# A change to a kernel

A Trainium2 kernel in raw Bass. Each change is traced through the code before it is run; then its result is given, and at the end why.

## The inputs

From the reference program:

~~~python
kernel_name = 'mk_flamingo_gated_d4_seqx_r8_8a6472'
~~~

The reference program's inputs, by name, type and shape:

~~~text
x: float32 [4, 512, 128]
ctx_1024: float32 [4, 77, 128]
mask_BxSxS2_bk0: bool [4, 512, 77]
mask_Bx1x1xS2_bf1: bool [4, 1, 1, 77]
g_xattn: float32 [4]
g_ffn: float32 [4]
L0_xattn_Wq: float32 [128, 128]
L0_xattn_bq: float32 [128]
L0_xattn_Wk: float32 [128, 128]
L0_xattn_bk: float32 [128]
L0_xattn_Wv: float32 [128, 128]
L0_xattn_bv: float32 [128]
L0_xattn_Wo: float32 [128, 128]
L0_xattn_bo: float32 [128]
L0_ffn_router_w: float32 [128, 8]
L0_ffn_router_b: float32 [8]
L0_ffn_expert_w: float32 [8, 128, 128]
L0_ffn_expert_b: float32 [8, 128]
L1_xattn_Wq: float32 [128, 128]
L1_xattn_Wk: float32 [128, 128]
L1_xattn_Wv: float32 [128, 128]
L1_xattn_gq: float32 [128]
L1_xattn_bq: float32 [128]
L1_xattn_gk: float32 [128]
L1_xattn_bk: float32 [128]
L1_xattn_gv: float32 [128]
L1_xattn_bv: float32 [128]
L1_ffn_gate_w: float32 [8, 128]
L1_ffn_wg: float32 [8, 512, 128]
L1_ffn_bg: float32 [8, 512]
L1_ffn_wi: float32 [8, 512, 128]
L1_ffn_bi: float32 [8, 512]
L1_ffn_wo: float32 [8, 128, 512]
L1_ffn_bo: float32 [8, 128]
L2_xattn_Wq: float32 [128, 1024]
L2_xattn_bq: float32 [1024]
L2_xattn_Wk: float32 [128, 1024]
L2_xattn_bk: float32 [1024]
L2_xattn_Wv: float32 [128, 1024]
L2_xattn_bv: float32 [1024]
L2_xattn_Wo: float32 [1024, 128]
L2_xattn_bo: float32 [128]
L2_ffn_g1: float32 [128]
L2_ffn_Wq: float32 [128, 128]
L2_ffn_Wdkv: float32 [128, 64]
L2_ffn_Wuk: float32 [64, 128]
L2_ffn_Wuv: float32 [64, 128]
L2_ffn_Wo: float32 [128, 128]
L2_ffn_g2: float32 [128]
L2_ffn_gate_w: float32 [128, 8]
L2_ffn_w1: float32 [8, 128, 256]
L2_ffn_w2: float32 [8, 256, 128]
L3_xattn_w_q: float32 [128, 128]
L3_xattn_b_q: float32 [128]
L3_xattn_w_k: float32 [128, 128]
L3_xattn_b_k: float32 [128]
L3_xattn_w_v: float32 [128, 128]
L3_xattn_b_v: float32 [128]
L3_xattn_w_o: float32 [128, 128]
L3_xattn_b_o: float32 [128]
L3_ffn_Wp1: float32 [128, 128]
L3_ffn_bp1: float32 [128]
L3_ffn_Wp2: float32 [128, 8]
L3_ffn_bp2: float32 [8]
L3_ffn_W1: float32 [8, 128, 256]
L3_ffn_b1: float32 [8, 256]
L3_ffn_W2: float32 [8, 256, 128]
L3_ffn_b2: float32 [8, 128]
L3_ffn_Wo: float32 [128, 128]
L3_ffn_bo: float32 [128]
~~~

## The kernel

This version passes the check below. Parts that the changes do not touch are left out, as marked.

~~~python
import numpy as np
import concourse.bass as bass
from concourse import mybir
from contextlib import ExitStack
F32 = mybir.dt.float32
BF16 = mybir.dt.bfloat16
F16 = mybir.dt.float16
I32 = mybir.dt.int32
U8 = mybir.dt.uint8
ALU = mybir.AluOpType
ACT = mybir.ActivationFunctionType
AX = mybir.AxisListType
B, S, D = 4, 512, 128
# ... lines 14 to 16 left out
P = 128
TB = S // P
# ... lines 19 to 31 left out
HALF = 4
# ... lines 33 to 35 left out
SEL = HID2 + J2 + J2 * D + 1
# ... lines 37 to 49 left out
X0, F0, X1, F1, X2, MLA, MOE, X3, F3 = range(9)
KV1 = 2
ROUNDS = {X0: 1, F0: 1, X1: 2, F1: 1, X2: 1, MLA: 2, MOE: 1, X3: 1, F3: 1}
TURNED = {X0: 1, F0: 1, X1: 2, F1: 1, X2: 1, MLA: 1, MOE: 0, X3: 1, F3: 1}
def before(table, s, kv):
    return sum(B * table[i] for i in range(s)) + (kv if s > X1 else 0)
ROUND0 = {s: before(ROUNDS, s, KV1) + (KV1 if s == X1 else 0) for s in range(9)}
TURN0 = {s: before(TURNED, s, 1) + (1 if s == X1 else 0) + (B - 1 if s == X0 else 0) for s in range(9)}
X_NEW = {X0: NT, F0: NT, X1: NT, F1: 2 * B, X2: NT, MLA: B, MOE: NT * E, X3: NT, F3: B}
XNEW0 = {s: 2 + sum(X_NEW[i] for i in range(s)) for s in range(10)}
LAYER = {X0: 0, X1: 1, X2: 2, X3: 3}
KV_PS0 = {X0: 0, X1: 2, X2: 3, X3: 3 + H}
KV_SB0 = {X0: 0, X3: 3}
FOLD = {X0: 0, X3: 1}
KEYED = {X0: 0, X1: 1, X3: 2}
SHARES = [(h, r, min(KEYS, r + P - (h * KEYS + r) % P)) for h in range(H)
          for r in (0, P - h * KEYS % P) if r < KEYS]
E0_LINKS = NT * (HALF - 1)
WARM = {MLA: 8, F3: 6}
FOLDS = 3 * H
BY_DVE = FOLDS // 3
EARLY = 3
HALVES = 2 * B
PARTS = 5
# ... lines 74 to 79 stand in the diff
RINGS = 3
HOLD = 4
SIGNS = 96
STACK = PIECES * PIECES * HD
# ... lines 84 to 86 left out
HELD = ((0, 0), (0, 1), (1, 1), (1, 2), (2, 3))
VWIDE = 2 * len(HELD) + 1
VCOLS = TB * VROW + 2 * (16 - VE)
def extra(k):
    for name, every, offset, first, count in (("keys", 16, -20, 1, B), ("queries", 16, -18, 1, B), ("values", 16, -6, 0, B),
                                              ("turn", 4, -3, 0, QUADS), ("out", 8, 15, 0, UNITS),
# ... lines 93 to 132 left out
class Chain:
    def __init__(self, eng, sem, base=0):
        self.eng, self.sem, self.base, self.k = eng, sem, base, 0
    def link(self, ins):
        self.k += 1
        ins.then_inc(self.sem, 1)
        self.eng.wait_ge(self.sem, self.base + self.k)
GROUPS = {
    "a": [("ident", P), ("hm", H), ("hg", H // RG), ("hk", len(HELD)), ("desc", E), ("gates", 8), ("ctxT", CK),
          ("0wq", D), ("0wk", D), ("0wv", D), ("0wo", D), ("0b", 3), ("0bo", D)],
    "k": [("1wq", D), ("1wkv", 2 * D), ("1gb", 4), ("1gv", 2 * D)],
# ... lines 144 to 148 left out
    "e": [("3wq", D), ("3wk", D), ("3wv", D), ("3wo", D), ("3b", 3), ("3bo", D), ("rot", P),
# ... lines 150 to 161 left out
def build(nc, x_in, packed, w_ffn1, w_moe, w_mla, split2, w_ffn3, rope, mask1, mask3, normed1, sums1, out):
    ctx = ExitStack()
    with ctx:
# ... lines 165 to 169 left out
        def w(name, rows=P):
            a, n = PLACE[name]
            return W[0:rows, a:a + n]
        x = sb("x", [P, NT, D])
        FT = sb("FT", [P, B * S])
# ... lines 175 to 180 left out
        VW = sb("VW", [P, B, NC, D])
        VBD = sb("VBD", [P, HK])
        att = sb("att", [P, 4, HK])
        PT = sb("PT", [P, 2, NC, P])
        C = sb("C", [P, B * HK])
        U = sb("U", [P, E * EXPERT])
# ... lines 187 to 223 left out
        xT_at = (xnT_s[:, :], q1_s[:, :])
# ... lines 225 to 229 left out
        cosT = U[:, 11264:11264 + S]
        sinT = U[:, 11264 + S:11264 + 2 * S]
# ... lines 232 to 240 left out
        xn3_at = (xn_s, PT[:, 1, 4:8, :], VW[:, B - 1, 0:4, :], VW[:, B - 1, 4:8, :])
# ... lines 242 to 266 left out
        rope_a, rope_b = PT[:, 0, 4:8, :].rearrange("p c n -> p (c n)"), PT[:, 1, 0:4, :].rearrange("p c n -> p (c n)")
# ... lines 268 to 309 left out
        ps = ctx.enter_context(nc.psum_tensor("ps", [P, 8, BANK], F32))
# ... lines 311 to 316 left out
        s_stats, s_aggr, s_ve, s_rstd, s_xn = map(sem, ("stats_done", "aggregated", "var_eps", "rstd_done", "normed"))
        turned, turned_sb = sem("turned"), sem("turned_copied")
# ... lines 319 to 323 left out
        q_ps, q_sb = sem("q_ps"), sem("q_sb")
        side_ps, side_sb, offset_set = sem("side_ps"), sem("side_sb"), sem("offset_set")
        rot_ps, roped = sem("rot_ps"), sem("roped")
        y_set, tables_set, scratch = sem("y_set"), sem("tables_set"), sem("scratch")
        kv_ps, kv_sb, kv_chain = sem("kv_ps"), sem("kv_sb"), sem("kv_chain")
        kbd, vbd, vw_ps, vw_sb, vw_bo = map(sem, ("kbd_done", "vbd_done", "vw_ps", "vw_sb", "vw_bo"))
# ... lines 330 to 343 left out
        e0_ps, e0_scaled, e0_added, e0_pair, e0_half, dve_chain = map(
            sem, ("e0_ps", "e0_scaled", "e0_added", "e0_pair", "e0_half", "dve_chain"))
# ... lines 346 to 365 left out
        def wait(eng, sm, value):
            if isinstance(value, int) and value <= 0:
                return
            eng.wait_ge(sm, value)
# ... lines 370 to 375 left out
        def cols(b, n=S):
            return bass.ds(b * n, n)
# ... lines 378 to 491 left out
        def _(pe):
            mm = pe.matmul
            ident = w("ident")
# ... lines 495 to 499 left out
            def turn(nth, rounds, s=None, b=0, bank=7):
                pe.wait_ge(s_xn, TB * rounds)
                two = s is not None and turn_bank(s, 1) != 7
                pe.wait_ge(turned_sb, nth if two else nth + 1)
# ... lines 504 to 508 left out
                t.then_inc(turned, 1)
            def prepare(s, after):
                starts(pe, s)
                ahead = 1 if turn_bank(s, 1) != 7 else 0
                if s in WARM:
                    pe.wait_ge(turned_sb, TURN0[s] + 1)
                    keep_warm(WARM[s])
                for b in range(B + ahead):
                    if b < B:
                        if b == 0 and ahead:
                            pe.wait_ge(turned_sb, TURN0[s] + 1)
# ... lines 520 to 522 left out
            def turned_copied(s, b):
                pe.wait_ge(turned_sb, TURN0[s] + b + 2)
# ... lines 525 to 530 left out
            def turn_weights(n):
                pe.wait_ge(w_ready, n + 1)
                pe.transpose(ps[:, 2, 0:P], w_all[:, :, :].rearrange("p t e -> p (t e)"), ident).then_inc(wT_ps, 1)
# ... lines 534 to 539 left out
            def fold_values(s, wo, b):
                n = FOLD[s] * B + b
                pe.wait_ge(vbd, n + 1)
                pe.wait_ge(vw_sb, n + (3 if s == X0 else 1))
# ... lines 544 to 550 left out
            def keys_values(s, part=None):
                if s in (X0, X3):
# ... lines 553 to 561 left out
                    if part == 2:
                        pe.wait_ge(kv_sb, KV_SB0[s] + 1)
                        mm(ps[:, 2, 0:CK], w("rot"), k3_s, start=True, stop=True).then_inc(kv_ps, 1)
                elif s == X1:
# ... lines 566 to 570 left out
                    mm(ps[:, 0, 0:D], minus_half[:, 0:1].to_broadcast([P, P]), w("1wq"), start=True, stop=True).then_inc(kv_ps, 1)
                else:
# ... lines 573 to 586 left out
                    for b in range(B):
                        if b >= 2:
                            pe.wait_ge(fold_act, FOLDS - BY_DVE + b - 1)
                        for c in range(NC):
                            m = P if c < NC - 1 else LAST
                            k = 3 * (b % 2) + c // 4
                            t = pe.transpose(ps[0:m, k, (c % 4) * D:(c % 4 + 1) * D], VWT[:, b, c * P:c * P + m],
                                             ident)
                        t.then_inc(fold_ps, 1)
            def cross(s):
# ... lines 597 to 617 left out
                def turn_probs(t):
                    pe.wait_ge(probs, t.n + n0 + 3)
                    if isinstance(t.n, int) and t.n == 0 and s in FOLD:
                        pe.wait_ge(vw_sb, (FOLD[s] + 1) * B + 1)
                    if s == X1 and t.n == 0:
                        pe.wait_ge(turned_sb, TURN0[X1] + 2 * B + 1)
                    for k in range(3):
# ... lines 625 to 627 left out
                        for c in range(4 * k, min(4 * k + 4, NC)):
                            m = P if c < NC - 1 else LAST
                            q = pe.transpose(ps[0:m, (3 if s == X2 else 4) + k, (c % 4) * P:(c % 4 + 1) * P],
                                             att[:, 2 + t.slot(2), c * P:c * P + m], ident)
# ... lines 632 to 656 left out
            def head_values():
                pe.wait_ge(extra_read, read("route", B - 1))
                pe.wait_ge(tables_set, 6)
                pe.wait_ge(kv_chain, 5)
                for j, (a, m) in enumerate(PART):
                    for b in range(B):
                        t = mm(ps[0:m, (3, 6, 7)[j], b * P:(b + 1) * P], ctx3[:, b, :, :].rearrange("p i k -> p (i k)")[:, a % 231:a % 231 + m],
                               w("3wv"), start=True, stop=True)
                    t.then_inc(vw_ps, 1)
                for b in range(B):
                    for j, (a, m) in enumerate(PART):
                        at = (3 * b + j) * 32
                        mm(ps[0:m, 2, at:at + 32], seen3[:, b, :, :].rearrange("p i k -> p (i k)")[:, a % 231:a % 231 + m],
                           even[:, :], start=True, stop=True)
                to = ps[:, 2, 3 * P:4 * P]
                mm(to, w("3b")[:, 2:3].to_broadcast([P, P]), w("3wo"), start=True, stop=False)
                mm(to, ident, w("3bo"), start=False, stop=True).then_inc(vw_ps, 1)
            def headwise(s, wo):
                n0, m0 = tiles_before(s), 0
                def score(t):
                    pe.wait_ge(shifted, n0 + t + 1)
                    if t % TB == 0:
                        pe.wait_ge(roped, t // TB + 1)
                    for g in range(RG):
                        rows = slice(32 * g, 32 * g + 32)
                        m = mm(ps[:, g, 0:GK], FT[rows, t * P:(t + 1) * P], KBG[rows, t // TB, :], start=True, stop=True)
# ... lines 683 to 686 left out
                def turn_exp(t, parts):
                    pe.wait_ge(expd, n0 + t + 3)
                    for j in parts:
                        a, m = PART[j]
                        pe.wait_ge(probsT, 3 * (n0 + t) + j + 1)
                        for g in range(RG):
                            q = pe.transpose(ps[0:m, 4 + j, g * P:(g + 1) * P],
                                             att[:, 2 + t % 2, g * GK + a:g * GK + a + m], ident)
                        q.then_inc(probsT_ps, 1)
                def weigh(t):
                    wait(pe, cross_taken, m0 + t)
# ... lines 698 to 704 left out
                                   start=False, stop=(j == 2))
                    q.then_inc(attn_out, 1)
                pe.wait_ge(kbd, KEYED[s] + 1)
                for k in range(NT + 3):
# ... lines 709 to 714 stand in the diff
                    if 0 <= k - 3 < NT:
                        output(k - 3)
                    if 0 <= k - 2 < NT:
                        turn_exp(k - 2, (1, 2))
# ... lines 719 to 724 stand in the diff
                x0 = XNEW0[MOE]
                def up(c, u):
                    e, j = divmod(u, J2)
                    pe.wait_ge(silu, c * units + UNIT0 + u - 1)
                    mm(ps[:, u % 2, :], W1M[:, e, j * P:(j + 1) * P], FT[:, cols(c)], start=True, stop=True)\
                        .then_inc(up_ps, 1)
                def down(c, u):
                    e, j = divmod(u, J2)
                    pe.wait_ge(silu, c * units + UNIT0 + u + 1)
# ... lines 734 to 739 left out
                for c in range(B):
                    pe.wait_ge(extra_read, read("rows", c))
                    up(c, 0)
                    for u in range(1, units):
                        up(c, u)
                        down(c, u - 1)
                        if c == 0 and u == 1:
                            keys_values(X3, 2)
                        if c == 0 and u == 2:
                            beside("route", B - 2)
                        if c == 0 and u == 4:
# ... lines 751 to 759 stand in the diff
                for u in us:
                    if u >= 6:
                        pe.wait_ge(ctx_sb, u - 5)
                    c = u // 2
# ... lines 764 to 784 left out
            def routed():
                def turn_rows(j):
# ... lines 787 to 791 left out
                    pe.transpose(ps[:, j % 2, 0:P], picked[:, j % RING, 0:D], ident).then_inc(got_ps, 1)
# ... lines 793 to 826 left out
            def turn_half(h):
                pe.wait_ge(s_xn, 2 * h + 2)
                pe.wait_ge(side_sb, side_turn(h))
                for i in range(2):
                    t = pe.transpose(half_of(h)[:, i * P:(i + 1) * P], xn_s[:, 2 * (h % 2) + i, :], ident)
                t.then_inc(side_ps, 1)
            def query_half(h):
                pe.wait_ge(side_sb, side_query(h))
                mm(half_of(h), w("0wq"), xnT_s[:, h % 2 * 2 * P:(h % 2 + 1) * 2 * P], start=True, stop=True).then_inc(side_ps, 1)
            def fold_piece(p):
                b = 2 + p // PARTS
                pe.wait_ge(vbd, b + 1)
                for i in range(2):
# ... lines 840 to 843 left out
                    if c == 0:
                        t = mm(to, ident, w("0bo"), start=False, stop=True)
# ... lines 846 to 871 left out
            turn(TURN0[X0], ROUND0[X0] + 1, s=X0, b=0)
            turned_copied(X0, 0)
            mm(ps[:, 6, :], w("0wq"), xnT_s[:, :], start=True, stop=True).then_inc(q_ps, 1)
# ... lines 875 to 877 left out
            def experts0(t):
                wait(pe, e0_scaled, t - 1)
                wait(pe, e0_added, t - 1)
# ... lines 881 to 884 left out
            pe.wait_ge(turned_sb, TURN0[F0] + B + 1)
            def turn_context():
                pe.wait_ge(s_xn, TB * (ROUND0[X1] - KV1 + 1))
                for i in range(TB):
                    t = pe.transpose(ps[:, 4, i * KEYS:(i + 1) * KEYS], kv_rows[0][:, i, :], ident[0:KEYS, 0:KEYS])
                t.then_inc(turned, 1)
            pe.wait_ge(consts, 2)
            for t in range(NT):
# ... lines 893 to 899 left out
                elif t == 2:
                    pe.wait_ge(turned_sb, TURN0[X1] + 1)
                    weighted_bias(0)
            def turn_x(b):
                pe.wait_ge(x_new, XNEW0[F0] + TB * (b + 1))
                pe.wait_ge(wb_added, B)
                pe.wait_ge(turned_sb, TURN0[X1] + b)
                for i in range(TB):
                    t = pe.transpose(ps[:, 5 - b % 2, i * P:(i + 1) * P], x[:, b * TB + i, :], ident)
                t.then_inc(turned, 1)
            def q1(b):
# ... lines 911 to 914 left out
                t.then_inc(q_ps, 1)
            def turn_q1(b):
                pe.wait_ge(s_xn, TB * (ROUND0[X1] + 2 * (b + 1)))
                pe.wait_ge(turned_sb, TURN0[X1] + B + b)
                for i in range(TB):
                    t = pe.transpose(ps[:, 5 - b % 2, i * P:(i + 1) * P], xn_at[(TURN0[X1] + B + b) % 2][:, i, :], ident)
                t.then_inc(turned, 1)
# ... lines 922 to 941 left out
            def latents(b):
                turned_copied(MLA, b)
                wait(pe, mla_sb, b)
                mm(ps[0:LAT, 6, :], w("mwd"), FT[:, cols(b)], start=True, stop=True).then_inc(mla_ps, 1)
                if b == 0:
                    pe.wait_ge(ld["moe"], 32)
                    mm(ps[:, 4, :], w_q, FT[:, cols(0)], start=True, stop=True).then_inc(first_ps, 1)
                elif b == 1:
                    mm(ps[:, 5, :], w_uk, c_s[0:LAT, cols(0)], start=True, stop=True).then_inc(first_ps, 1)
# ... lines 951 to 954 left out
            def beside(name, n):
# ... lines 956 to 962 left out
                if name == "keys":
                    t = mm(bank, w_uk, c_s[0:LAT, cols(n)], start=True, stop=True)
                elif name == "queries":
                    t = mm(bank, w_q, FT[:, cols(n)], start=True, stop=True)
# ... lines 967 to 974 left out
                elif name == "out":
                    pe.wait_ge(oT_sb, n + 1)
                    for i in range(TB):
                        t = pe.transpose(bank[:, block_of(i)], oT[:, block_of(i)], ident)
                elif name == "rows":
                    pe.wait_ge(s_xn, TB * (ROUND0[MOE] + n + 1))
                    for i in range(TB):
                        t = pe.transpose(bank[:, block_of(i)], xn_at[n % 2][:, i, :], ident)
                elif name == "route":
                    for i in range(TB):
                        at = n * S + i * P
                        t = mm(bank[:, i * E:(i + 1) * E], FT[:, at:at + P], w("mgw"), start=True, stop=True)
                elif name == "mix":
                    for i in range(TB):
                        t = pe.transpose(bank[:, block_of(i)], o_s[:, n * TB + i, :], ident)
# ... lines 990 to 993 left out
            def score(step, way):
# ... lines 995 to 998 left out
                wait(pe, qk_max, t - RINGS + 1)
                mm(ps[:, 2 * (t % RINGS), 0:(i + 1) * P], queries[0:STACK, n % HOLD, g, i * P:(i + 1) * P],
                   keys[0:STACK, n % HOLD, g, 0:(i + 1) * P], start=True, stop=True).then_inc(qk_ps, 1)
            def score_by_key(step, j):
# ... lines 1003 to 1006 left out
                wait(pe, kq_exp, t - RINGS + 1)
# ... lines 1008 to 1010 left out
            def weigh(n, j):
                u, m = divmod(n, 2)
                b, c = divmod(u, 2)
                if j == 0:
                    if n % 4 == 0:
                        pe.wait_ge(extra_read, read("values", b))
                    if m == 0:
                        wait(pe, oT_sb, u)
# ... lines 1019 to 1026 left out
            for k in STEPS:
# ... lines 1028 to 1042 left out
                if k == 16 * B + 7:
                    keys_values(X3, 0)
                if ahead:
                    score(k + LEAD, 3)
                if now:
# ... lines 1048 to 1082 stand in the diff
            mm(ps[:, 6, 0:B], w("wp1"), FT[:, S - 1:B * S:S], start=True, stop=True).then_inc(pol, 1)
            pe.wait_ge(pol_sb, 1)
            for b in range(B):
                t = mm(ps[:, 7, b * E:(b + 1) * E], hp_s[:, b:b + 1].to_broadcast([P, P]), w("wp2"),
# ... lines 1087 to 1089 left out
            def up3(t):
                pe.wait_ge(sel_done, t.n + 1)
                for f in range(J2):
                    mm(ps[:, 4 * t.slot(2) + f, :], sel[:, t.slot(2), f * P:(f + 1) * P], FT[:, cols(t.n)],
                       start=True, stop=True).then_inc(h3_ps, 1)
            def down3(t):
                wait(pe, r3_sb, t.n)
# ... lines 1097 to 1110 left out
        def _(act):
            go = act.activation
            ident = w("ident")
            act.wait_ge(ld["a"], 16)
            go(tg[:, :], w("gates"), ACT.Tanh).then_inc(tanh_done, 1)
            def turned_copy(s, b, k, copies):
                act.wait_ge(turned, TURN0[s] + k * B + b + 2)
                for dst, scale, bias in copies:
                    if bias is not None:
                        t = go(dst, ps[:, turn_bank(s, b), :], ACT.Identity, scale=scale, bias=bias)
# ... lines 1121 to 1124 left out
                t.then_inc(turned_sb, 1)
# ... lines 1126 to 1131 left out
            def fold_values(s, b):
                n = b + FOLD[s] * B
                act.wait_ge(vw_ps, n + (5 if s == X0 else 3))
                copy_vw(b, fold_bank(s, b)).then_inc(vw_sb, 1)
            def keys_values(s, part=None):
                if s in (X0, X3):
# ... lines 1138 to 1141 left out
                    if part in (0, None):
                        act.wait_ge(kv_ps, KV_PS0[s] + 1)
                        go(k_to, ps[:, k0, 0:CK], ACT.Identity, bias=b_[:, 1:2]).then_inc(kv_sb, 1)
                    if part in (1, None):
                        act.wait_ge(kv_ps, KV_PS0[s] + 2)
                        go(vT_s, ps[:, k0 + 1, 0:CK], ACT.Identity, bias=b_[:, 2:3]).then_inc(kv_sb, 1)
# ... lines 1148 to 1161 left out
            def cross(s, scale):
                n0 = tiles_before(s)
                k0 = 3 if s == X2 else 4
                def stage(t):
                    act.wait_ge(scores, t.n + n0 + 1)
                    q = FT[:, bass.ds(t.n * P, P)]
# ... lines 1168 to 1171 left out
                def exponent(t):
                    if s == X1:
                        act.wait_ge(rowmax, t.n + n0 + 1)
                        act.wait_ge(probsT_ps, t.n * 3 + 3 * n0 + 3)
                        wait(act, recip, t.n + n0 - 1)
                        for h in range(SPLIT, H):
                            keys = slice(h * KEYS, (h + 1) * KEYS)
                            go(att[:, 2 + t.slot(2), keys], att[:, t.slot(2), keys], ACT.Exp,
                               bias=mx[:, t.slot(2), h:h + 1], accum_out=rs[:, t.slot(2), h:h + 1])
# ... lines 1181 to 1197 left out
                def last_queries(t):
                    if isinstance(t.n, int) and t.n == 1:
                        queries1(B - 1)
                        act.wait_ge(turned_sb, TURN0[X1] + 2 * B + 1)
# ... lines 1202 to 1210 left out
            def head_values(n):
                act.wait_ge(vbd, B + 1)
                if n == VWIDE - 1:
                    act.wait_ge(vw_ps, 10)
                    go(bias_h, ps[:, 2, 3 * P:4 * P], ACT.Copy, scale=tg[:, 3:4]).then_inc(vw_sb, 1)
                    return
                (j, i), pair = HELD[n % len(HELD)], n % len(HELD)
                m, mine = PART[j][1], slice(i * HD, (i + 1) * HD)
                if n < len(HELD):
                    act.wait_ge(vw_ps, 7 + j)
                    go(VH[0:m, :, j, :, mine], ps[0:m, (3, 6, 7)[j], :].rearrange("p (b g r) -> p b g r", b=B, g=RG)[:, :, :, mine],
                       ACT.Copy, scale=w("hk", m)[:, pair:pair + 1]).then_inc(vw_sb, 1)
                else:
# ... lines 1224 to 1229 stand in the diff
                    act.wait_ge(shifted, n0 + t + 2)
                    act.wait_ge(probsT_ps, 3 * (n0 + t) + 3)
                    go(att[:, 2 + t % 2, :], att[:, t % 2, :], ACT.Exp, scale=scale).then_inc(expd, 1)
                def take(t):
# ... lines 1234 to 1243 left out
                        go(PH[0:m, RG * j:RG * (j + 1), :].rearrange("p c n -> p (c n)"), ps[0:m, 4 + j, :], ACT.Copy)\
                            .then_inc(probsT, 1)
                for k in range(NT + 3):
                    if k == 2:
# ... lines 1248 to 1253 stand in the diff
                        take(k - 3)
                    if 0 <= k - 2 < NT:
                        copy_turned(k - 2, (1, 2))
            def gate_exp(n, chain, src, dst):
# ... lines 1258 to 1262 left out
            def hidden():
                units = E * J2
                for c in range(B):
                    for u in range(units):
                        act.wait_ge(up_ps, c * units + UNIT0 + u + 1)
                        act.wait_ge(down_ps, c * units + UNIT0 + u + 1)
                        go(hh[:, u % 2, :], ps[:, u % 2, :], ACT.Silu).then_inc(silu, 1)
                        if c == 0 and u == 4:
# ... lines 1271 to 1278 stand in the diff
            def routed():
                def rows(j):
                    act.wait_ge(got_ps, j + 1)
                    if j >= 2:
                        act.wait_ge(gi_ps, 2 * (j - 1))
                    go(pickedT[:, j % 2, :], ps[:, j % 2, 0:P], ACT.Copy).then_inc(got_sb, 1)
                def swish(j):
# ... lines 1286 to 1288 left out
                    for c in range(J1):
# ... lines 1290 to 1292 left out
                        go(sg1[:, k, c * P:(c + 1) * P], ps[:, 2 + 2 * k, c * P:(c + 1) * P], ACT.Silu,
                           bias=chosen1[:, k, at:at + 1]).then_inc(silu1, 1)
# ... lines 1295 to 1311 left out
            def normed_half(h):
                if h == 2:
                    act.wait_ge(offset_set, 2)
                for i in range(2):
                    k = 2 * h + i
                    go(xn_s[:, 2 * (h % 2) + i, :], x[:, k, :], ACT.Identity, scale=rstd[:, k:k + 1],
                       bias=offset[:, k:k + 1]).then_inc(s_xn, 1)
# ... lines 1319 to 1321 left out
            def queries_half(h):
                act.wait_ge(side_ps, side_query(h) + 1)
                go(FT[:, 2 * h * P:2 * (h + 1) * P], half_of(h), ACT.Identity, bias=w("0b")[:, 0:1]).then_inc(side_sb, 1)
# ... lines 1325 to 1363 left out
            act.wait_ge(q_ps, B)
            go(FT[:, cols(0)], ps[:, 6, :], ACT.Identity, bias=w("0b")[:, 0:1]).then_inc(q_sb, 1)
            act.wait_ge(q_sb, B)
            first_cross()
            starts(act, F0)
            for b in range(B):
                turned_copy(F0, b, 0, [(FT[:, cols(b)], None, None)])
                go(VW[:, b, :, :], ident.unsqueeze(1).to_broadcast([P, NC, D]), ACT.Copy, scale=0.0).then_inc(zeros_set, 1)
            gate_exp(0, 3, G[:, 1, :, :], G[:, 2, :, :])
            def scale0(t):
                act.wait_ge(e0_ps, t + 1)
                wait(act, e0_pair, t - 1)
                wait(act, e0_half, t - 1)
# ... lines 1377 to 1380 left out
            def context1():
                act.wait_ge(turned, TURN0[X1] + 1)
                go(kT_s, ps[:, 4, 0:CK], ACT.Identity, scale=w("1gb")[:, 2:3], bias=w("1gb")[:, 3:4])\
                    .then_inc(turned_sb, 1)
# ... lines 1385 to 1392 left out
            def turned_x(b):
                act.wait_ge(turned, TURN0[X1] + b + 2)
                if b >= 2:
                    act.wait_ge(q_ps, B + b - 1)
                go(xT_at[b % 2], ps[:, 5 - b % 2, :], ACT.Copy).then_inc(turned_sb, 1)
            def queries1(b):
                act.wait_ge(turned, TURN0[X1] + B + b + 2)
                go(FT[:, cols(b)], ps[:, 5 - b % 2, :], ACT.Identity, scale=w("1gb")[:, 0:1],
                   bias=w("1gb")[:, 1:2]).then_inc(turned_sb, 1)
            def normed_q1(b):
                nth = TURN0[X1] + B + b
                act.wait_ge(offset_set, 2 * b + 4)
                act.wait_ge(turned, nth)
                for i in range(TB):
                    k = b * TB + i
                    go(xn_at[nth % 2][:, i, :], ps[:, Q1_BANK[b], i * D:(i + 1) * D], ACT.Identity,
                       scale=rstd[:, k:k + 1], bias=offset[:, k:k + 1]).then_inc(s_xn, 2)
# ... lines 1410 to 1413 left out
            act.wait_ge(turned_sb, TURN0[X1] + B + 2)
# ... lines 1415 to 1422 left out
            act.wait_ge(turned_sb, TURN0[X1] + B + 4)
            second_cross()
            starts(act, F1)
            for b in range(B):
                turned_copy(F1, b, 0, [(FT[:, cols(b)], None, None)])
            def take_projected(us):
                for u in us:
                    c = u // 2
                    act.wait_ge(kv_ps, KV_PS0[X2] + u + 1)
                    go((kT2, vT2)[u % 2][c], ps[:, u % 6, 0:CK], ACT.Identity,
                       bias=w("2b")[:, 8 + 8 * (u % 2) + c:9 + 8 * (u % 2) + c]).then_inc(ctx_sb, 1)
# ... lines 1434 to 1445 left out
            for b in range(B):
                turned_copy(X2, b, 0, [(FT[:, cols(b)], None, None)])
            act.wait_ge(turned_sb, TURN0[X2] + B + 1)
# ... lines 1449 to 1451 left out
            for b in range(B):
                turned_copy(MLA, b, 0, [(FT[:, cols(b)], w("mg")[:, 0:1], None)])
                act.wait_ge(mla_ps, b + 1)
                go(c_s[0:LAT, cols(b)], ps[0:LAT, 6, :], ACT.Copy).then_inc(mla_sb, 1)
# ... lines 1456 to 1462 left out
            def beside(name, n):
# ... lines 1464 to 1486 left out
                elif name == "turn":
                    wait(act, neg_set, n)
                    t = go(negT[SIGNS:SIGNS + PIECES * WAYS, :], ps[SIGNS:SIGNS + PIECES * WAYS, 7, :], ACT.Copy)
                elif name == "rows":
                    t = go(FT[:, cols(n)], bank, ACT.Copy, scale=w("mg")[:, 1:2])
# ... lines 1492 to 1494 left out
            def exponent(step, j):
                n, g = divmod(step, WAYS)
                t = WAYS * step + j
                if g == 0 and j == 0:
                    wait(act, pv_ps, n - 1)
# ... lines 1500 to 1502 left out
            for k in STEPS:
                if k >= 13 and (k - 13) % 8 == 0 and (k - 13) // 8 < UNITS:
# ... lines 1505 to 1518 left out
                if k == 60:
                    gate_exp_moe(0)
                if k == 16 * B + 7:
# ... lines 1522 to 1543 stand in the diff
            for b in range(B):
                turned_copy(F3, b, 0, [(FT[:, cols(b)], None, None)])
            act.wait_ge(pol, 1)
            go(hp_s[:, :], ps[:, 6, 0:B], ACT.Gelu, bias=w("bp1")).then_inc(pol_sb, 1)
            def gelu3(t):
                sl = t.slot(2)
                wait(act, r3_ps, t.n - 1)
                for f in range(J2):
                    act.wait_ge(h3_ps, t.n * J2 + f + 1)
                    go(hh3[:, sl, f, :], ps[:, 4 * sl + f, :], ACT.Gelu, bias=sel[:, sl, HID2 + f:HID2 + f + 1])\
                        .then_inc(h3_sb, 1)
            def result3(t):
                act.wait_ge(r3_ps, t.n + 1)
                wait(act, o3_ps, t.n)
                go(r_s[:, :, :].rearrange("p i d -> p (i d)"), ps[:, 2, :], ACT.Identity,
                   bias=sel[:, t.slot(2), SEL - 1:SEL]).then_inc(r3_sb, 1)
            skewed_loop(act, [(result3, 1), (gelu3, 0)], B, 2)
        @block.gpsimd
        def _(pool):
# ... lines 1563 to 1588 left out
            def headwise(s):
                m0 = 0
                pool.wait_ge(vw_sb, VWIDE + 5)
                pool.wait_ge(s_xn, TB * (ROUND0[s] + B))
# ... lines 1593 to 1605 left out
            pool.wait_ge(s_xn, TB)
# ... lines 1607 to 1632 left out
            pool.wait_ge(s_xn, TB * ROUND0[X1])
# ... lines 1634 to 1687 left out
            def split(side, b, ops):
                rest, pieces, chain, flat_set = ((k_rest, k_pieces, k_chain, k_flat), (q_rest, q_pieces, q_chain, q_flat))[side]
                done, spilled = ((k_split, k_spilled), (q_split, q_spilled))[side]
                for op in ops:
                    if op == 0:
                        pool.wait_ge(flat_set, b + 1)
                        wait(pool, spilled, 16 * b)
# ... lines 1695 to 1733 left out
            def spread(n):
                wait(pool, diag_set, WAYS * n - 2)
# ... lines 1736 to 1778 left out
        def _(dve):
# ... lines 1780 to 1800 left out
            def normed(n, n_turn, src, dst, b, rms=None, rows=P, rounds=1):
                dve.wait_ge(s_rstd, n + 1)
                if n_turn is not None:
                    wait(dve, turned, n_turn)
                for i in range(TB):
                    k = b * TB + i
                    if rms is not None:
                        ts(dst(i), src(i), rms[0:rows, k:k + 1], None, ALU.mult).then_inc(s_xn, 1)
                    else:
                        ts(dst(i), src(i), mv[0:rows, k, 0:1], rstd[0:rows, k:k + 1], ALU.subtract, ALU.mult)\
                            .then_inc(s_xn, rounds)
# ... lines 1812 to 1820 left out
            def norm_x(s, first=0):
                moments_of_x(s, first)
                for b in range(B):
# ... lines 1824 to 1826 left out
                    else:
                        normed(ROUND0[s] + b, TURN0[s] + b, rows_of(x, b), xn_of(TURN0[s] + b), b)
            def norm_y(s, n, rms):
                for b in range(B):
                    normed(n + b, TURN0[s] + b, rows_of(y, b), xn_of(TURN0[s] + b), b, rms=rms)
            def row(t, b, i):
                return t[:, tok(b, i), :].rearrange("p t d -> p (t d)")
            def block_keys(s):
                dst = KBG.rearrange("p b (h k) -> p b h k", k=KEYS)
                if s == X1:
                    dve.wait_ge(turned_sb, TURN0[X1] + 1)
# ... lines 1838 to 1910 left out
            def headwise(s):
# ... lines 1912 to 1921 left out
                def divide(t):
                    dve.wait_ge(attn_out, n0 + t + 3)
                    wait(dve, cross_ps, m0 + t - 1)
                    v.reciprocal(over_sum, ps[:, 7, P:2 * P]).then_inc(recip, 1)
                    dve.wait_ge(recip, n0 + t + 1)
                    tt(weighed_h[:, t % 2, :], ps[:, 7, 0:P], over_sum, ALU.mult).then_inc(probs, 1)
                for k in range(NT + 2):
                    if k < NT:
# ... lines 1930 to 1935 stand in the diff
                    if k >= TB * B - B + 2 and k - (NT - TB + 2) < EARLY:
                        b = k - (NT - TB + 2)
                        dve.wait_ge(x_new, XNEW0[s] + (b + 1) * TB)
                        moments(ROUND0[s + 1] + b, rows_of(x, b), b)
            def gate(s, n, base, tanh):
                c = Chain(dve, gate_chain, base)
# ... lines 1942 to 1989 left out
            moe_chain = Chain(dve, gate_chain, TOP1 + TOP2)
# ... lines 1991 to 2027 left out
            def experts():
                units = E * J2
                per = E * TB
                x0 = XNEW0[MOE]
                for c in range(B):
                    for e in range(E):
                        dve.wait_ge(down_ps, c * units + UNIT0 + (e + 1) * J2 + 2)
# ... lines 2035 to 2042 left out
                            beside("route", B - 1)
                            choose_experts(1)
                        if c == 0 and e == 5:
# ... lines 2046 to 2053 stand in the diff
                        if c >= 1 and e == 4:
                            normed_x3(c - 1)
            def mix_and_moments(b):
                xb, yb = x[:, b * TB:(b + 1) * TB, :], y[:, b * TB:(b + 1) * TB, :]
                stt(xb, yb, tg[:, 6:7], xb, ALU.mult, ALU.add).then_inc(x_mixed, 1)
                dve.wait_ge(x_mixed, b + 1)
                moments(ROUND0[X3] + b, rows_of(x, b), b)
# ... lines 2061 to 2066 stand in the diff
                dve.wait_ge(kv_ps, KV_PS0[X3] + 2)
                c = key_chain
                perb = lambda a: a.rearrange("p (b k) -> p b k", k=KEYS)
                table = lambda a: a[:, 0:KEYS].unsqueeze(1).to_broadcast([P, B, KEYS])
                c.link(v.tensor_copy(seen, mask3_u8[:, :]))
                c.link(tt(perb(kA_s), perb(k3_s), table(cosT), ALU.mult))
                c.link(tt(perb(kB_s), perb(ps[:, 2, 0:CK]), table(sinT), ALU.mult))
# ... lines 2074 to 2090 left out
            def dispatch():
                c = Chain(dve, rank_chain)
# ... lines 2093 to 2139 left out
                c = Chain(dve, plan_chain)
# ... lines 2141 to 2204 left out
            v.tensor_copy(identb[:, :], w("ident")).then_inc(bf_done, 1)
# ... lines 2206 to 2218 left out
            dve.wait_ge(kv_sb, KV_SB0[X3])
# ... lines 2220 to 2222 left out
            tt(w("1wq"), means_s, w("1wq"), ALU.add).then_inc(consts, 1)
# ... lines 2224 to 2260 left out
            def moments_of_q1(b):
                dve.wait_ge(q_ps, B + b + 1)
# ... lines 2263 to 2284 left out
            for b in range(B):
                normed(ROUND0[X2] + b, TURN0[X2] + b, rows_of(x, b), xn_of(TURN0[X2] + b), b)
# ... lines 2287 to 2303 left out
            for b in range(B):
                if b + 1 < B:
                    normed(n0 + b + 1, None, rows_of(x, b + 1), rows_of(y, b + 1), b + 1)
                nth = TURN0[MLA] + b
                dve.wait_ge(s_xn, TB * (n0 + min(2 * b + 2, B + b)))
# ... lines 2309 to 2312 left out
            def largest(step, way):
                n, g = divmod(step, WAYS)
                t, i = WAYS * step + way, TB - 1 - way
                if g == 0 and way == 0:
                    wait(dve, nm_split, n - 1)
                dve.wait_ge(qk_ps, t + 1)
                wait(dve, qk_max, t - 1)
# ... lines 2320 to 2322 left out
            def beside(name, n):
                if name == "out":
# ... lines 2325 to 2328 left out
                    v.reciprocal(rec[:, :, :, :].unsqueeze(4), o[:, :, :, :, HD:VE]).then_inc(dve_chain, 1)
                    dve.wait_ge(dve_chain, E0_LINKS + n + 1)
# ... lines 2331 to 2360 left out
                    weigh_experts(0)
                    rows_for_experts(B - 2)
            starts(dve, MOE)
            rows_for_experts(B - 1)
# ... lines 2365 to 2381 stand in the diff
            dve.wait_ge(y_set, 1)
            moments_of_x(F3, EARLY)
            for b in range(B):
                normed(ROUND0[F3] + b, None, rows_of(x, b), rows_of(y, b), b)
            for b in range(B):
                yb = y[:, b * TB:(b + 1) * TB, :]
                dve.wait_ge(turned, TURN0[F3] + b + 2)
# ... lines 2389 to 2391 left out
            c = Chain(dve, dve_chain, E0_LINKS + UNITS + 2 * B)
# ... lines 2393 to 2406 left out
            def select(t):
                wait(dve, r3_ps, t.n - 1)
                wait(dve, r3_sb, t.n - 1)
# ... lines 2410 to 2427 left out
def _pack(i):
    f = np.float32
    ident = np.eye(P, dtype=f)
    rot = np.zeros((P, P), f)
    for k in range(0, P, 2):
        rot[k + 1, k] = -1.0
        rot[k, k + 1] = 1.0
# ... lines 2435 to 2437 left out
    v = {
        "ident": ident,
        "hg": (np.arange(P)[:, None] // HD % (H // RG) == np.arange(H // RG)[None, :]).astype(f),
        "hk": np.stack([(a + np.arange(P)) // KEYS == i for (a, _), i in ((PART[j], i) for j, i in HELD)], 1).astype(f),
# ... lines 2442 to 2445 left out
        "0wq": i["L0_xattn_Wq"].T, "0wk": i["L0_xattn_Wk"].T, "0wv": i["L0_xattn_Wv"].T, "0wo": i["L0_xattn_Wo"].T,
# ... lines 2447 to 2450 left out
        "1wq": i["L1_xattn_Wq"], "1wkv": np.concatenate([i["L1_xattn_Wk"], i["L1_xattn_Wv"]], 1),
# ... lines 2452 to 2469 left out
        "3wq": i["L3_xattn_w_q"], "3wk": i["L3_xattn_w_k"], "3wv": i["L3_xattn_w_v"], "3wo": i["L3_xattn_w_o"],
        "3b": np.stack([i["L3_xattn_b_q"], i["L3_xattn_b_k"], i["L3_xattn_b_v"]], 1),
        "3bo": _rows(i["L3_xattn_b_o"]), "rot": rot,
# ... lines 2473 to 2534 left out
~~~

## The check

Each version is built for the chip and then run in the instruction-level simulator with its race detector on. The run must end, and the outputs must be finite and agree with the reference within bounds. A version can fail by a data race, a semaphore race, a deadlock, NaN or inf, wrong values, a read of memory that it has not written, or a refusal by the build. The simulator fills memory that was never written with NaN and refuses most reads of bytes that still belong to an earlier tile. The race detector takes semaphore waits and drains, with what follows from them, as order. Queue order serves between TensorE's matmuls and transposes, except in the row-tile case below; on another engine it does not order a compute instruction's write after an earlier compute instruction's read, whatever the distance. It also counts as data races, when nothing orders them, two engines on one PSUM bank and 32-partition quadrant, reads included; two matmuls from different row tiles of one tiling mode into one bank and quadrant; and two Pool instructions in which different Q7 cores both read or both write the same 16 partitions, the cores being counted from each operand's start partition. A wait on an engine's compute instruction covers its earlier compute instructions. Most reads of SBUF or PSUM bytes last written under another tensor's name are refused, padding included.

## Change 1, to the kernel above

~~~diff
--- before.py
+++ after.py
@@ -74,6 +74,7 @@
 AHEAD = 2
 UNIT0 = 2
 Q1_BANK = (2, 3, 6, 7)
+ROT_BANK = (3, 3, 6, 7)
 UNITS, QUADS, WAYS = 2 * B, 4 * B, 4
 LEAD = 8
 LAG = 5
@@ -709,6 +710,9 @@
                     if k < NT:
                         score(k)
                     if k == 0:
+                        turn_x3(B - 1)
+                    if k == 1:
+                        q3(B - 1)
                         rotate(B - 1)
                     if 0 <= k - 2 < NT:
                         turn_exp(k - 2, (0,))
@@ -719,6 +723,23 @@
                         if k == 2:
                             pe.wait_ge(roped, B)
                         weigh(k - 2)
+            def turn_x3(b):
+                pe.wait_ge(s_xn, TB * (ROUND0[X3] + b + 1))
+                pe.wait_ge(vw_sb, len(HELD) + 5)
+                pe.wait_ge(turned_sb, TURN0[X3] + b)
+                for i in range(TB):
+                    t = pe.transpose(ps[:, 7, i * P:(i + 1) * P], xn3_at[b][:, i, :], ident)
+                t.then_inc(turned, 1)
+            def q3(b):
+                turned_copied(X3, b)
+                pe.wait_ge(q_sb, b + B)
+                wait(pe, roped, b)
+                mm(ps[:, 6, :], w("3wq"), xT_at[b % 2], start=True, stop=True).then_inc(q_ps, 1)
+            def rotate(b):
+                pe.wait_ge(q_sb, b + B + 1)
+                wait(pe, roped, b)
+                mm(ps[:, ROT_BANK[b], :], w("rot"), FT[:, b * S:(b + 1) * S], start=True, stop=True)\
+                    .then_inc(rot_ps, 1)
             def experts():
                 units = E * J2
                 per = E * TB
@@ -751,9 +772,16 @@
                             beside("rows", B - 1)
                         if c == 0 and u == 6:
                             beside("route", B - 1)
-                        if c == 2 and u == 4:
+                        if c == 1 and u == 5:
                             head_values()
+                        if c >= 2 and u == 1:
+                            rotate(c - 2)
+                        if c >= 1 and u == 12:
+                            turn_x3(c - 1)
+                        if c >= 1 and u == 14:
+                            q3(c - 1)
                     down(c, units - 1)
+                rotate(B - 2)
             def project2(us):
                 pe.wait_ge(ld["c"], 16)
                 pe.wait_ge(turned_sb, TURN0[F1] + B + 1)
@@ -1048,35 +1076,8 @@
                     score_by_key(k, 2)
             pe.wait_ge(ld["moe"], 32)
             experts()
-            def turn_x3(b):
-                pe.wait_ge(s_xn, TB * (ROUND0[X3] + b + 1))
-                pe.wait_ge(turned_sb, TURN0[X3] + b)
-                for i in range(TB):
-                    t = pe.transpose(ps[:, 7 if b % 2 == 0 else 3, i * P:(i + 1) * P], xn3_at[b][:, i, :], ident)
-                t.then_inc(turned, 1)
-            def q3(b):
-                turned_copied(X3, b)
-                pe.wait_ge(q_sb, b + B)
-                mm(ps[:, 6, :], w("3wq"), xT_at[b % 2], start=True, stop=True).then_inc(q_ps, 1)
-            def rotate(b):
-                pe.wait_ge(q_sb, b + B + 1)
-                wait(pe, roped, b - 1)
-                mm(ps[:, 7 if b == B - 1 else 4 + b % 2, :], w("rot"), FT[:, b * S:(b + 1) * S], start=True, stop=True)\
-                    .then_inc(rot_ps, 1)
             pe.wait_ge(vw_sb, VWIDE + 5)
-            turn_x3(0)
-            turn_x3(1)
-            q3(0)
             starts(pe, X3)
-            rotate(0)
-            q3(1)
-            turn_x3(2)
-            rotate(1)
-            q3(2)
-            turn_x3(3)
-            rotate(2)
-            q3(3)
-            pe.wait_ge(turned_sb, TURN0[X3] + B + 1)
             headwise(X3, w("3wo"))
             prepare(F3, None)
             pe.wait_ge(turned_sb, TURN0[F3] + B + 1)
@@ -1224,6 +1225,14 @@
                     act.wait_ge(vw_ps, 10)
                     go(OH[0:m, :, j, mine], ps[0:m, 2, 0:3 * P].rearrange("p (b j r) -> p b j r", b=B, j=3)[:, :, j, 0:HD],
                        ACT.Copy, scale=w("hk", m)[:, pair:pair + 1]).then_inc(vw_sb, 1)
+            def turned_x3(b):
+                act.wait_ge(turned, TURN0[X3] + b + 2)
+                if b >= 2:
+                    act.wait_ge(q_ps, 2 * B + b - 1)
+                go(xT_at[b % 2], ps[:, 7, :], ACT.Copy).then_inc(turned_sb, 1)
+            def queries3(b):
+                act.wait_ge(q_ps, 2 * B + b + 1)
+                go(FT[:, cols(b)], ps[:, 6, :], ACT.Identity, bias=w("3b")[:, 0:1]).then_inc(q_sb, 1)
             def headwise(s, scale):
                 n0, m0 = tiles_before(s), 0
                 def exponent(t):
@@ -1248,6 +1257,9 @@
                         act.wait_ge(roped, B)
                     if 0 <= k - 1 < NT:
                         exponent(k - 1)
+                    if k == 1:
+                        turned_x3(B - 1)
+                        queries3(B - 1)
                     if 0 <= k - 2 < NT:
                         copy_turned(k - 2, (0,))
                     if 0 <= k - 3 < NT:
@@ -1271,8 +1283,12 @@
                             beside("rows", B - 1)
                         if c == 0 and u == 9:
                             gate_exp_moe(1)
-                        if 6 <= (c - 2) * units + u < 6 + VWIDE:
-                            head_values((c - 2) * units + u - 6)
+                        if 6 <= (c - 1) * units + u < 6 + VWIDE:
+                            head_values((c - 1) * units + u - 6)
+                        if c >= 1 and u == 12:
+                            turned_x3(c - 1)
+                        if c >= 1 and u == 14:
+                            queries3(c - 1)
             def gate_exp_moe(half):
                 at = half_of_tiles[half]
                 gate_exp(2 + half, TOP1 + TOP2 + 11 + 17 * half, GM[:, 10, at, 0:1], GM[:, 11, at, 0:1])
@@ -1522,22 +1538,6 @@
                     keys_values(X3, 0)
             hidden()
             go(hp_s[:, :], w("gates")[:, 0:B], ACT.Exp)
-            def turned_x3(b):
-                act.wait_ge(turned, TURN0[X3] + b + 2)
-                if b >= 2:
-                    act.wait_ge(q_ps, 2 * B + b - 1)
-                go(xT_at[b % 2], ps[:, 7 if b % 2 == 0 else 3, :], ACT.Copy).then_inc(turned_sb, 1)
-            def queries3(b):
-                act.wait_ge(q_ps, 2 * B + b + 1)
-                go(FT[:, cols(b)], ps[:, 6, :], ACT.Identity, bias=w("3b")[:, 0:1]).then_inc(q_sb, 1)
-            turned_x3(0)
-            turned_x3(1)
-            queries3(0)
-            queries3(1)
-            turned_x3(2)
-            queries3(2)
-            turned_x3(3)
-            queries3(3)
             headwise(X3, HD ** -0.5)
             starts(act, F3)
             go(hp_s[:, :], w("gates")[:, 0:B], ACT.Gelu)
@@ -1930,6 +1930,9 @@
                         largest(k)
                         shift(k)
                     if k == 0:
+                        normed_x3(B - 1)
+                        rope3(B - 2)
+                    if k == 1:
                         rope3(B - 1)
                     if 0 <= k - 2 < NT:
                         divide(k - 2)
@@ -2046,8 +2049,10 @@
                             weigh_experts(1)
                         if c == 0 and e == 6:
                             rope_keys()
-                        if c == 1 and e == 2:
+                        if c == 0 and e == 7:
                             fill_keys()
+                        if c >= 2 and e == 2:
+                            rope3(c - 2)
                         if c >= 1 and e == 1:
                             dve.wait_ge(x_new, c * per + x0)
                             mix_and_moments(c - 1)
@@ -2061,6 +2066,13 @@
             def normed_x3(b):
                 normed(ROUND0[X3] + b, None, rows_of(x, b), lambda i: xn3_at[b][:, i, :], b)
             key_chain = Chain(dve, kv_chain, 2)
+            roping = Chain(dve, dve_chain, E0_LINKS + UNITS)
+            def rope3(b):
+                dve.wait_ge(rot_ps, b + 1)
+                roping.link(tt(rope_a, FT[:, cols(b)], cosT, ALU.mult))
+                roping.link(tt(rope_b, ps[:, ROT_BANK[b], :], sinT, ALU.mult))
+                tt(FT[:, cols(b)], rope_a, rope_b, ALU.add).then_inc(roped, 1)
+                dve.wait_ge(roped, b + 1)
             def rope_keys():
                 dve.wait_ge(ld["e"], 32)
                 dve.wait_ge(ld["rope"], 16)
@@ -2365,17 +2377,6 @@
             experts()
             starts(dve, X3)
             mix_and_moments(B - 1)
-            roping = Chain(dve, dve_chain, E0_LINKS + UNITS)
-            def rope3(b):
-                dve.wait_ge(rot_ps, b + 1)
-                roping.link(tt(rope_a, FT[:, cols(b)], cosT, ALU.mult))
-                roping.link(tt(rope_b, ps[:, 7 if b == B - 1 else 4 + b % 2, :], sinT, ALU.mult))
-                tt(FT[:, cols(b)], rope_a, rope_b, ALU.add).then_inc(roped, 1)
-                dve.wait_ge(roped, b + 1)
-            rope3(0)
-            normed_x3(B - 1)
-            rope3(1)
-            rope3(2)
             headwise(X3)
             starts(dve, F3)
             ts(bo3[:, :], w("3fbo"), 0.3, None, ALU.mult).then_inc(y_set, 1)
~~~

### Trace

1. The hunks in order.
 - Constants: `ROT_BANK = (3, 3, 6, 7)` names the PSUM bank of each rotation.
 - PE `headwise`: `turn_x3(B - 1)` at k=0; `q3(B - 1)` and `rotate(B - 1)` at k=1.
 - PE definitions: `turn_x3` uses bank 7 only and gains a `vw_sb` wait of `len(HELD) + 5` = 10; `q3` gains a wait on `roped` b; `rotate` waits `roped` b and uses `ROT_BANK`.
 - PE `experts`: `head_values()` moves from c=2,u=4 to c=1,u=5; `rotate(c-2)` at u=1, `turn_x3(c-1)` at u=12, `q3(c-1)` at u=14, `rotate(B-2)` at the end.
 - PE tail: the serial X3 sequence goes, with its `turned_sb` wait of `TURN0[X3] + B + 1`.
 - ACT: `turned_x3` reads bank 7; it and `queries3` move into `hidden` (u=12, u=14) and `headwise` k=1; `head_values(n)` starts one c earlier.
 - DVE: `fill_keys` moves to c=0,e=7; `rope3(c-2)` at e=2; `normed_x3(3)` and `rope3(2)` in `headwise` k=0, `rope3(3)` at k=1; the `roping` chain is defined earlier.

2. Names. On PE, `headwise` and `experts` call closures that are bound before `experts()` and `headwise(X3, ...)` run. On DVE, `roping` and `rope3` follow the definition of `experts` but precede its call. ACT binds `turned_x3` before `headwise` and `hidden` are called. No name is unbound.

3. Trip counts. E*J2 units run per c. `gates` and `desc` do not give E, but the DVE tests `e == 7` and `e == 6`, and the ACT tests run to u=14. With E=8 and J2=2, units = 16, so u=12 and u=14 exist. `VWIDE` = 2*5+1 = 11, so ACT runs n=0..9 at c=1,u=6..15 and n=10 at c=2,u=0. All eleven are covered.

4. Does `head_values` hang at c=1,u=5? It waits `extra_read` of route 3, `tables_set` 6 and `kv_chain` 5. The key chain has base 2, and its third link, the one reading bank 2 through `kB_s`, gives 5. It runs at DVE c=0,e=6, needing only earlier downs. `fill_keys` at c=0,e=7 waits on `down(0, 15)`, which PE issues before c=1. ACT's `vbd` wait of B+1 is at c=1,u=6, later again. The sources of `tables_set` and the body of `fill_keys` are left out. Nothing printed closes a cycle.

5. The `head_values` banks. PE fills 3, 6, 7 and 2. ACT reads 3, 6, 7 for n=0..4, taking `vw_sb` from 5 to 10. `turn_x3(0)` waits exactly 10 before touching bank 7. Later `q3(0)` on bank 6 and `rotate(0)` on bank 3 follow in the PE stream, behind the same wait. Bank 2 stays with n=5..10, and PE waits `VWIDE + 5` = 16 before `headwise` writes it. Closed.

6. First trip, c=1. DVE's `normed_x3(0)` at e=4 waits for downs through unit 9; PE has issued `down(1, 11)` by u=12. `turn_x3(0)` sees `s_xn`; `vw_sb` 10 is reached at ACT u=10. ACT at u=12 sees `turned` at TURN0+2 and writes `xT_at[0]`, raising `turned_sb` to TURN0+2. PE at u=14 waits that in `turned_copied`, then raises `q_ps` to 2B+1 = 9. ACT at u=14 waits 9 and raises `q_sb` to 5. No engine waits on a later item of its partner.

7. Does the single bank 7 break `turn_x3(b)`? Its own wait, `turned_sb` >= TURN0+b, shows only copy b-2. But `q3(b-1)` comes earlier on PE and waits `turned_sb` >= TURN0+b+1, which is copy b-1. For b=3 the covering `q3(2)` is at c=3,u=14. The missing distance is supplied there.

8. `xT_at[b % 2]`. `turned_x3(2)` overwrites slot 0 after `q_ps` 2B+1, the completion of `q3(0)`. `turned_x3(3)` waits 2B+2, that of `q3(1)`. Closed.

9. FT. `up(c, u)` reads `FT[:, cols(c)]`; `queries3(c-1)` writes column block c-1. The `q3(c-1)` whose `q_ps` it awaits lies after all ups of c-1, and a wait covers earlier TensorE work. For b=3 all of `experts` is earlier. Route reads of FT ended at c=0.

10. Middle trip, c=2 and c=3. `rotate(0)` at c=2,u=1 needs `q_sb` 5, given at c=1,u=14. `rope3(0)` at e=2 needs `rot_ps` 1. `rotate(1)` at c=3,u=1 reuses bank 3 and waits `roped` 1, so the read is finished. `rope3(1)` at c=3,e=2 brings `roped` 2. `rotate(2)` after the loop waits `q_sb` 7 and `roped` 2, then uses bank 6, last read by `queries3(2)`, whose increment made the 7.

11. The end in `headwise`. PE k=0: `score(0)` writes banks 0 to 3; bank 3 was freed by the `roped` 2 wait of `rotate(2)`. DVE does `largest(0)`, `shift(0)`, `normed_x3(3)`, `rope3(2)`, giving `roped` 3. PE `turn_x3(3)` waits for `normed_x3(3)`; it does not block `score(0)`. PE k=1: `score(1)` needs `shift(0)`; `q3(3)` waits `turned_sb`, `q_sb` 7, `roped` 3, so bank 6 is no longer read. `rotate(3)` waits `q_sb` 8 and writes bank 7, which ACT has read.

12. Could k=1 deadlock? ACT does `exponent(0)`, needing `shift(0)`, then `turned_x3(3)` and `queries3(3)`. DVE does `largest(1)`, `shift(1)`, then `rope3(3)`, needing `rotate(3)`. PE has already issued `score(1)`. ACT's `roped` B wait stands at k=2, after these. The chain runs forward only.

13. PE k=2. `turn_exp(0, ...)` reuses banks 4 to 6; bank 6 was read by `queries3(3)`, closed by `q_sb` 8. `weigh(0)` waits `roped` B before bank 7. `score(4)`, `score(8)` and `score(12)` wait `roped` 2, 3 and 4.

14. DVE scratch and chain. `rope_a` is `PT[:, 0, 4:8]` and `rope_b` is `PT[:, 1, 0:4]`, disjoint from `xn3_at[1]`, `PT[:, 1, 4:8]`. Each `rope3` ends waiting `roped`, so the next write follows the last read. Two links times four give 8 = 2*B, the base of the later chain. Each `tt` reads SBUF plus at most one PSUM input, within the one-PSUM-input limit that the Trainium skill gives for VectorE. `cosT` and `sinT` were awaited through `ld["rope"]` at c=0,e=6.

15. New overlap of lifetimes. `q1_s`, `xnT_s`, PT scratch and `VW[:, B-1, 4:8]` now live beside expert work and the first tiles' `att`. `att`, PT and VW are distinct tensors; the placing of `xnT_s`, `q1_s`, `hh`, `PH` and `VH` is left out. `copy_turned` starts at k=2 behind `roped` B. No printed line shows a clash.

16. The dropped `turned_sb` wait of TURN0+B+1 is replaced by `q3(3)`, which waits for the same value. Weighing: the riskiest access is `turn_x3` with the one bank 7, closed by `turned_copied` in the preceding `q3`. The forecast is a pass, with the left-out aliases and the earlier `fill_keys` as the remaining risk.

Verdict before the run: it passes the check (chance of passing: 73 in 100).

### Result

The version passed the check.

## Why change 1 passed

A near version deadlocked:

~~~text
DeadlockException: Deadlock detected!
simulate(): machine quiescent with 9 timeline(s) still parked — deadlock:
  Core 0: PE waits for ACT, ACT waits for PE.
  The program has branches, so an instruction said to be still to come may never run.
  Core 0: PE is stuck at I-5502 (EventSemaphore, just before kernel.py:731): vw_sb (Sem147) is 12 and must be >= 16. ACT I-9353 (Activation, kernel.py:1225) would add 1, but comes 4 instructions after I-9347, where ACT is stuck; 3 more instructions would add to it.
[cut]
~~~

From that version to this one:

~~~diff
--- before.py
+++ after.py
@@ -726,5 +726,5 @@
             def turn_x3(b):
                 pe.wait_ge(s_xn, TB * (ROUND0[X3] + b + 1))
-                pe.wait_ge(vw_sb, VWIDE + 5)
+                pe.wait_ge(vw_sb, len(HELD) + 5)
                 pe.wait_ge(turned_sb, TURN0[X3] + b)
                 for i in range(TB):
@@ -1077,4 +1077,5 @@
             pe.wait_ge(ld["moe"], 32)
             experts()
+            pe.wait_ge(vw_sb, VWIDE + 5)
             starts(pe, X3)
             headwise(X3, w("3wo"))
~~~

The place likeliest to break is the PE/ACT handshake around `turn_x3(0)` at c=1, u=12. On ACT, `head_values(0)` to `head_values(4)` run at u=6 to u=10 and raise `vw_sb` from 5 to 10. These are the copies that read banks 3, 6 and 7. The line `pe.wait_ge(vw_sb, len(HELD) + 5)` asks for exactly 10, so bank 7 is free and PE needs nothing that lies behind ACT's `turned_x3(0)`.

The near version asked for `VWIDE + 5` = 16 there. Its message shows `vw_sb` at 12: 5 plus n=0 to n=6, the last at u=12. ACT then likely stands at the `turned` wait of `turned_x3(0)` (I-9347; its wait is cut off). The four missing increments, I-9353 and three more, are n=7 to n=10, after that wait. PE would raise `turned` only past its own wait, so the two engines wait on each other.

The copies behind the full count of 16 must still come before `headwise`, because `head_values` n=5 to n=10 reads bank 2, which `score` rewrites. The wait `pe.wait_ge(vw_sb, VWIDE + 5)` after `experts()` states that order, with nothing left in a cycle; the `silu` waits of `down` from c=2, u=1 on already imply it, since ACT runs n=10 at c=2, u=0.

The deciding rule comes from the code: an in-order stream cannot wait for increments that its partner issues only after waiting for an increment which that stream issues past its own wait. The message confirms it.

On a chip. No chip run of this version is shown, and a pass in the simulator leaves that open.

The trace in hindsight. The forecast was right. Step 6 decided it: "`vw_sb` 10 is reached at ACT u=10", with step 5 placing the remaining bank 2 readers behind the later wait for 16. Step 16 ranks bank 7 reuse first; the near run shows the `vw_sb` threshold to be the tighter place.

Step 4 is false in "needing only earlier downs": `rope_keys` also waits on `ld["e"]`, `ld["rope"]` and `kv_ps` at `KV_PS0[X3] + 2`.

Step 3 infers E=8 and J2=2 from the tests; the message's 12, with 4 to come, does not test this, because at c=1 the index of `head_values` is u-6 whatever the number of units. Steps 4 and 15 rest on left-out `fill_keys`, `tables_set` and buffer placement; the pass settles these for the simulator only.

To carry over. When serial work is interleaved into another engine's loop, count the semaphore value that engine can have reached at the same trip before it waits back, and ask there only for the increments that guard the reused bank, leaving the full count to a wait after the loop.
